# A change to a kernel

A Trainium2 kernel in raw Bass. Each change is traced through the code before it is run; then its result is given, and at the end why.

## The inputs

From the reference program:

~~~python
kernel_name = 'mk_conv_attn_hybrid_d2_conv_nchw256_r4_58e235'
~~~

The reference program's inputs, by name, type and shape:

~~~text
x: float32 [16, 64, 56, 56]
L0_conv_w1: float32 [16, 64, 1, 1]
L0_conv_w2: float32 [16, 16, 3, 3]
L0_conv_w3: float32 [64, 16, 1, 1]
L0_conv_g1: float32 [1, 16, 1, 1]
L0_conv_b1: float32 [1, 16, 1, 1]
L0_conv_g2: float32 [1, 16, 1, 1]
L0_conv_b2: float32 [1, 16, 1, 1]
L0_conv_g3: float32 [1, 64, 1, 1]
L0_conv_b3: float32 [1, 64, 1, 1]
L1_attn_Wqkv: float32 [64, 192]
L1_attn_Wproj: float32 [64, 64]
L1_attn_bproj: float32 [64]
L1_ffn_gate_w: float32 [64, 8]
L1_ffn_gate_b: float32 [8]
L1_ffn_w1: float32 [8, 64, 256]
L1_ffn_b1: float32 [8, 256]
L1_ffn_w2: float32 [8, 256, 64]
L1_ffn_b2: float32 [8, 64]
~~~

## The kernel

This version passes the check below. Parts that the changes do not touch are left out, as marked.

~~~python
from contextlib import ExitStack
import concourse.bass as bass
from concourse import mybir
ALU = mybir.AluOpType
ACT = mybir.ActivationFunctionType
# ... lines 6 to 11 stand in the diff
PIX = H * W
TOK = NIMG * PIX
CB = 16
NQ = 4
HC = 448
RPC = HC // W
# ... lines 18 to 21 left out
VW = HD + 1
NB = 7
GT = 2 * NB
GW = NB * P
NG = TOK // (GT * P)
E, F = 8, 256
CAP = -(-5 * TOK // (4 * E))
TPE = -(-CAP // (2 * P)) * 2
# ... lines 30 to 40 stand in the diff
        image, pixel = divmod(start + at, PIX)
        n = min(length - at, PIX - pixel)
        out.append((image, pixel, at, n))
        at += n
    return out
def spread(a, axis, count):
    a = a.unsqueeze(axis)
    shape = list(a.shape)
    shape[axis] = count
    return a.broadcast_to(shape)
# ... lines 51 to 56 left out
def conv_stage(nc, n):
    with ExitStack() as ctx:
        def sb(name, shape, dt=F32):
            return ctx.enter_context(nc.sbuf_tensor(name, shape, dt))
        def sem(name):
            return ctx.enter_context(nc.semaphore(name))
# ... lines 63 to 69 left out
        w1f = sb("w1f", [P, 32])
        w1s = sb("w1s", [P, 32], BF16)
        w2f = sb("w2f", [P, 9, P])
# ... lines 73 to 92 left out
        ones = sb("ones", [P, P])
        junk = sb("empty_rows", [P, 16, ROW])
        zero = sb("zero_rows", [P, 16, CIN])
        c1 = sb("c1", [P, 3, P])
        pmod = sb("pmod", [P, 1])
        ps = [ctx.enter_context(nc.psum_tensor(f"cps{i}", [P, 512], F32)) for i in range(4)]
        psT = [ctx.enter_context(nc.psum_tensor(f"cpt{i}", [P, NB * P], BF16)) for i in range(2)]
        psG = ctx.enter_context(nc.psum_tensor("cpg", [P, 512], F32))
        psS = ctx.enter_context(nc.psum_tensor("cpsm", [P, 512], F32))
        xin = [sem(f"x_in{i}") for i in range(XR)]
        w_in, zeroed, iot, cst = sem("w_in"), sem("w_zeroed"), sem("iota_done"), sem("consts")
# ... lines 104 to 110 left out
        def _(sp):
# ... lines 112 to 242 left out
            def link(ins):
                step[0] += 1
                ins.then_inc(bn_step, 1)
                dve.wait_ge(bn_step, step[0])
# ... lines 247 to 318 left out
def build(nc, a):
    with ExitStack() as ctx:
        def sb(name, shape, dt=F32):
            return ctx.enter_context(nc.sbuf_tensor(name, shape, dt))
        def sem(name):
            return ctx.enter_context(nc.semaphore(name))
        n = Net(a)
        n.slots = nc.dram_tensor("slots", (SLOTS, ROW), F32, kind="Internal").ap()
        n.y_tok = nc.dram_tensor("y_tok", (TOK, CIN), F32, kind="Internal").ap()
# ... lines 328 to 333 stand in the diff
        n.part_b = sb("part_b", [P, CIN], BF16)
        n.mask = sb("mask", [P, 2, HEADS, WIN], BF16)
# ... lines 336 to 339 left out
        n.gate = sb("gate", [P, 2 * E])
        n.bp = sb("bp", [3, 4 * P], BF16)
        n.ones3 = sb("ones3", [3, P], BF16)
        n.gate_b = sb("gate_b", [P, E])
# ... lines 344 to 350 stand in the diff
        expert_stage(nc, n)
def const_stage(nc, n):
    with ExitStack() as ctx:
        def sb(name, shape, dt=F32):
            return ctx.enter_context(nc.sbuf_tensor(name, shape, dt))
        def sem(name):
            return ctx.enter_context(nc.semaphore(name))
        brow = sb("brow", [1, 2, P])
        bpart = sb("bpart", [1, 3, 4, P], BF16)
        z, s, dz, w_in, d, moved = sem("k_memsets"), sem("k_selects"), sem("k_zeroed"), sem("k_weights"), sem("k_dve"), sem("k_moved")
        block = ctx.enter_context(nc.Block())
        @block.vector
        def _(dve):
# ... lines 364 to 368 left out
            for part in range(3):
                ins = dve.tensor_copy(bpart[:, part, 0, :], brow[:, 0, :])
# ... lines 371 to 383 left out
        def _(sp):
            sp.wait_ge(dz, 3)
            for j in range(2):
# ... lines 387 to 391 left out
                sp.dma_start(brow[:, 0, r], n.b_proj).then_inc(w_in, 16)
            sp.dma_start(n.gate_b[:, :], n.gate_bias.broadcast_to([P, n.gate_bias.shape[1]])).then_inc(moved, 16)
            sp.wait_ge(d, 18)
            for part in range(3):
                sp.dma_start(n.bp[part:part + 1, :], bpart[:, part, :, :].rearrange("o r c -> o (r c)")).then_inc(moved, 16)
            sp.wait_ge(moved, 16 * 4)
        @block.gpsimd
        def _(pool):
            def select(out, pattern, op, base, mult, fill):
                select.k += 1
                pool.affine_select(out=out, in_=out, compare_op=op, fill=fill, base=base, pattern=pattern,
# ... lines 403 to 414 stand in the diff
                select(m, [[0, 2], [0, HEADS], [-1, WIN]], ALU.is_ge, 0, 1, NEG)
                select(m, [[0, 2], [0, HEADS], [1, WIN]], ALU.is_ge, RADIUS, -1, NEG)
# ... lines 417 to 436 left out
def attention_stage(nc, n):
    with ExitStack() as ctx:
        def sb(name, shape, dt=F32):
            return ctx.enter_context(nc.sbuf_tensor(name, shape, dt))
        def sem(name):
            return ctx.enter_context(nc.semaphore(name))
        xg = sb("xg", [P, GW])
# ... lines 444 to 449 stand in the diff
        kx = sb("kx", [P, 2, HEADS, GW])
        vs = sb("vs", [P, NB, 2, 2, 2, HD])
# ... lines 452 to 457 left out
        rl = sb("rl", [P, 2, 2 * HEADS])
        sx = sb("sx", [P, 6, GT])
# ... lines 460 to 475 stand in the diff
        O = [ctx.enter_context(nc.psum_tensor(f"O{i}", [P, 512], F32)) for i in range(2)]
        M = [ctx.enter_context(nc.psum_tensor(f"M{i}", [P, 512], F32)) for i in range(3)]
        x_in, s_in, const = sem("x_in"), sem("s_in"), sem("a_const")
        s_ready, s_max, s_sub, s_exp = sem("s_ready"), sem("s_max"), sem("s_sub"), sem("s_exp")
        pt_ready, pt_copied, o_ready, o_recip, o_done = (sem("pt_ready"), sem("pt_copied"), sem("o_ready"),
                                                         sem("o_recip"), sem("o_done"))
        ready = {op: sem(f"{op}_ready") for op in ("t", "rank", "ot", "xt", "pr", "q", "k", "v", "zt", "gate")}
        taken = {op: sem(f"{op}_taken") for op in ("t", "rank", "ot", "xt", "pr", "q", "kd", "ka", "v", "zt", "gate")}
        ln = {(w, k): sem(f"{w}_{k}") for w in ("x", "z") for k in ("sum", "mean", "centered", "square", "sum2", "var", "rstd", "norm")}
# ... lines 485 to 496 stand in the diff
            return 0 <= i - 1 < NG
        def has_r(i):
            return 0 <= i - 2 < NG
        def chunk(c):
            b0, nb = CHUNKS[c]
            return b0, nb, nb * P
        plan, last = {}, [None, None, None]
        turn = 0
        for i in BODIES:
            for op in ORDER:
                part = part_of(op)
# ... lines 508 to 510 left out
                bank = turn % 3
# ... lines 512 to 530 left out
        def _(sp):
# ... lines 532 to 547 left out
        def _(pe):
# ... lines 549 to 553 left out
            def t(g, c):
                b0, nb, w = chunk(c)
                bank = free(f"t{c}", g)
# ... lines 557 to 559 left out
                for b in range(nb):
# ... lines 561 to 563 left out
                    for part in range(3):
                        mm = pe.matmul(out, s2g[:, cols], n.w3p[:, part, :], start=False, stop=(part == 2))
                mm.then_inc(ready["t"], 1)
            def transposed(op, src, g, c, wait):
                b0, nb, w = chunk(c)
# ... lines 569 to 652 left out
            for i in BODIES:
                for s in range(NB):
                    B = i * NB + s
# ... lines 656 to 692 left out
        def _(act):
# ... lines 694 to 704 left out
            def take(op, g, c, dst, wait=None):
                b0, nb, w = chunk(c)
# ... lines 707 to 712 left out
            for i in BODIES:
                for s in range(NB):
                    B = i * NB + s
# ... lines 716 to 738 left out
                    if s == 4 and has_x(i):
                        if i >= 1:
                            act.wait_ge(s_ready, i * NB)
                        for c in range(2):
                            b0, nb, w = chunk(c)
                            act.wait_ge(ready["q"], 2 * (i + 1) + c + 1)
                            for j in range(2):
                                ins = act.activation(qT[:, (i + 1) % 2, j, b0 * P:b0 * P + w],
# ... lines 747 to 749 left out
                        b0, nb, w = chunk(1)
                        act.wait_ge(ready["k"], 2 * (i + 1) + 2)
                        for h in range(HEADS):
                            ins = act.activation(kx[:, (i + 1) % 2, h, b0 * P:b0 * P + w], bank_of("k1", i + 1)[:, 0:w],
                                                 ACT.Copy, scale=n.hmask[:, h:h + 1])
                        ins.then_inc(taken["ka"], 1)
                    if s == 5:
                        if has_z(i):
                            act.wait_ge(ln["z", "centered"], i)
                            if has_x(i):
                                act.wait_ge(ln["x", "sum2"], i + 2)
                            else:
                                act.wait_ge(ln["z", "sum2"], i - 1)
                            act.activation(sq[:, :, :, :], xn[:, :, :, :], ACT.Square).then_inc(ln["z", "square"], 1)
                        if has_x(i):
                            for c in range(2):
                                take("v", i + 1, c,
# ... lines 767 to 772 stand in the diff
                        act.wait_ge(r_step, R_STEPS * (i - 2) + 3)
                        act.activation(lw[:, 0, :, :], lw[:, 0, :, :], ACT.Exp).then_inc(r_exp, 1)
        @block.vector
        def _(dve):
# ... lines 777 to 782 left out
            def ln_mean(w, src, st, g):
                dve.wait_ge(ln[w, "rstd"], g)
                dve.tensor_reduce(st[:, 0, :].rearrange("p (b j) -> p b j", j=2), src, AX.X, ALU.add)\
                    .then_inc(ln[w, "sum"], 1)
                dve.wait_ge(ln[w, "sum"], g + 1)
                dve.wait_ge(ln[w, "norm"], g)
                dve.tensor_scalar(st[:, 1, :], st[:, 0, :], 1.0 / CIN, None, ALU.mult).then_inc(ln[w, "mean"], 1)
            def ln_var(w, st, g):
                dve.wait_ge(ln[w, "square"], g + 1)
                dve.tensor_reduce(st[:, 2, :].rearrange("p (b j) -> p b j", j=2), sq[:, :, :, :], AX.X, ALU.add)\
                    .then_inc(ln[w, "sum2"], 1)
                dve.wait_ge(ln[w, "sum2"], g + 1)
                dve.tensor_scalar(st[:, 3, :], st[:, 2, :], 1.0 / CIN, LN_EPS, ALU.mult, ALU.add)\
                    .then_inc(ln[w, "var"], 1)
            def t_clip(g):
# ... lines 798 to 817 stand in the diff
                src = spread(bank_of("k0", g)[:, 0:w], 1, HEADS)
                dve.tensor_tensor(kx[:, g % 2, :, b0 * P:b0 * P + w], src,
                                  spread(n.hmask[:, :], 2, w), ALU.mult).then_inc(taken["kd"], 1)
            step = [0]
            def link(ins):
                step[0] += 1
                ins.then_inc(r_step, 1)
                dve.wait_ge(r_step, step[0])
# ... lines 826 to 832 left out
            def route_b(g):
# ... lines 834 to 837 left out
                link(dve.tensor_tensor(lw[:, 0, :, :], L, spread(top, 2, E), ALU.subtract))
                link(dve.tensor_tensor(lw[:, 1, :, :], lw[:, 1, :, :], spread(n.em8[:, :], 1, GT), ALU.mult))
                link(dve.tensor_reduce(rt[:, 1, :], lw[:, 1, :, :], AX.X, ALU.min))
                link(dve.tensor_tensor(ohf[:, :, :], spread(n.em8[:, :], 1, GT),
                                       spread(rt[:, 1, :], 2, E), ALU.is_equal))
# ... lines 843 to 851 stand in the diff
                def by_expert(a):
                    return a.rearrange("p (b j e) -> p e j b", b=NB, j=2)
                def ordered(a):
                    return a.rearrange("p e (j b) -> p e j b", j=2)
                link(dve.tensor_copy(flat4(cnt), by_expert(bank[:, GT * E:2 * GT * E])))
# ... lines 857 to 863 left out
                dve.tensor_tensor(flat4(sd), by_expert(bank[:, 0:GT * E]), flat4(cnt), ALU.add).then_inc(taken["rank"], 1)
# ... lines 865 to 868 left out
                link(dve.tensor_tensor(rt[:, 4, :], rt[:, 4, :], rt[:, 3, :], ALU.add))
                link(dve.tensor_scalar(rt[:, 5, :], rt[:, 1, :], float(ES), float(E * ES), ALU.mult, ALU.add))
                if g >= 2:
                    dve.wait_ge(scat[g % 2], 16 * GT * (g // 2))
                dve.tensor_tensor(dest[:, g % 2, :, :], rt[:, 5, :].rearrange("p (b j) -> p b j", j=2),
# ... lines 874 to 885 stand in the diff
                if b == 0 and g >= 2:
                    dve.wait_ge(ready["ot"], 2 * (g - 1))
# ... lines 888 to 890 left out
                dve.reciprocal(rl[:, B % 2, :], o[:, :, HD]).then_inc(o_recip, 1)
                dve.wait_ge(o_recip, B + 1)
                dve.tensor_tensor(ob[:, g % 2, b, :, :], o[:, :, 0:HD], spread(rl[:, B % 2, :], 2, HD),
                                  ALU.mult).then_inc(o_done, 1)
            for i in BODIES:
                for s in range(NB):
                    B = i * NB + s
# ... lines 898 to 920 left out
                    if s == 2 and has_x(i):
                        ln_var("x", sx, i + 1)
                    if s == 3 and has_z(i):
                        residual(i - 1)
                    if s == 4 and has_x(i):
                        keys(i + 1)
# ... lines 927 to 934 stand in the diff
            pool.iota(ids[:, :, :], [[P, NB], [GW, 2]], base=0, channel_multiplier=1,
                      allow_small_or_imprecise_dtypes=True).then_inc(ids_step, 1)
            pool.wait_ge(ids_step, 2)
            for hh in range(2):
# ... lines 939 to 962 stand in the diff
                                   spread(st[:, 4, :].rearrange("p (b j) -> p b j", j=2), 3, CIN),
# ... lines 964 to 974 stand in the diff
                    if s == 0 and has_x(i):
                        center("x", i + 1, xn, sx)
                    if s == 2 and has_x(i):
                        scale("x", i + 1, xn, sx)
                    if s == 3 and has_z(i):
                        center("z", i - 1, xn, sz)
                    if s == 5 and has_z(i):
# ... lines 982 to 988 stand in the diff
    with ExitStack() as ctx:
        def sb(name, shape, dt=F32):
# ... lines 991 to 1073 stand in the diff
                        sp.dma_start(n.out[image, :, pixel:pixel + m],
                                     out[64 * j:64 * j + 64, g % 2, at:at + m]).then_inc(stored[g % 2], 16)
            for q in range(2):
                sp.wait_ge(stored[q], 16 * sum(n_out[q::2]))
# ... lines 1078 to 1231 stand in the diff
    import numpy as _np
    import concourse.bacc as _bacc
    from concourse import mybir as _mybir
    from concourse.bass_utils import run_bass_kernel_spmd as _run
    a = _np.asarray
    arrays = {
# ... lines 1238 to 1242 left out
        "g3": a(L0_conv_g3).reshape(1, CIN),
        "b3": a(L0_conv_b3).reshape(1, CIN),
        "w_qkv": a(L1_attn_Wqkv),
        "w_proj": a(L1_attn_Wproj),
        "b_proj": a(L1_attn_bproj).reshape(1, CIN),
# ... lines 1248 to 1256 stand in the diff
    aps = {k: nc.dram_tensor(f"in_{k}", v.shape, _mybir.dt.from_np(v.dtype), kind="ExternalInput").ap()
           for k, v in arrays.items()}
    aps["out"] = nc.dram_tensor("out_0", (NIMG, CIN, PIX), F32, kind="ExternalOutput").ap()
# ... lines 1260 to 1262 left out
~~~

## The check

Each version is built for the chip and then run in the instruction-level simulator with its race detector on. The run must end, and the outputs must be finite and agree with the reference within bounds. A version can fail by a data race, a semaphore race, a deadlock, NaN or inf, wrong values, a read of memory that it has not written, or a refusal by the build. The simulator fills memory that was never written with NaN and refuses most reads of bytes that still belong to an earlier tile.

## Change 1, to the kernel above

~~~diff
--- before.py
+++ after.py
@@ -6,6 +6,7 @@
 AX = mybir.AxisListType
 F32 = mybir.dt.float32
 BF16 = mybir.dt.bfloat16
+F16 = mybir.dt.float16
 I32 = mybir.dt.int32
 P = 128
 NIMG, CIN, H, W = 16, 64, 56, 56
@@ -30,11 +31,10 @@
 ES = TPE * P
 SLOTS = E * ES
 NOWHERE = 1048576.0
-ROW = CIN + 4
-RP, RI, RM, RS = CIN, CIN + 1, CIN + 2, CIN + 3
+ROW = CIN + 2
+RP, RI = CIN, CIN + 1
 CHUNKS = ((0, 4), (4, 3))
 BN_EPS = LN_EPS = 1e-5
-FLT_MAX = 3.4028235e38
 def pieces(start, length):
     out, at = [], 0
     while at < length:
@@ -328,6 +328,7 @@
         n.s2_dram = nc.dram_tensor("s2_dram", (NIMG, CB, PIX), BF16, kind="Internal").ap()
         n.ident = sb("ident", [P, P])
         n.ident_b = sb("ident_b", [P, P], BF16)
+        n.ident_h = sb("ident_h", [P, P], F16)
         n.mhalf = sb("minus_half", [P, CIN])
         n.pcol = sb("pcol", [P, 4])
         n.w3p = sb("w3p", [33, 3, P], BF16)
@@ -344,7 +345,7 @@
         n.tri = sb("tri", [P, P], BF16)
         n.ones_b = sb("ones_b", [P, P], BF16)
         n.em8 = sb("em8", [P, E])
-        n.t2 = sb("t2", [P, NG, NB, 2, ROW])
+        n.t2 = sb("t2", [P, NG, NB, 2, CIN])
         const_stage(nc, n)
         conv_stage(nc, n)
         attention_stage(nc, n)
@@ -403,12 +404,12 @@
                                    channel_multiplier=mult).then_inc(s, 1)
                 pool.wait_ge(s, select.k)
             select.k = 0
-            ts = [(n.ident[:, :], 0.0), (n.ident_b[:, :], 0.0), (n.mhalf[:, :], -0.5), (n.mask[:, :, :, :], 0.0),
+            ts = [(n.ident[:, :], 0.0), (n.ident_b[:, :], 0.0), (n.ident_h[:, :], 0.0), (n.mhalf[:, :], -0.5), (n.mask[:, :, :, :], 0.0),
                   (n.hmask[:, :], 1.0), (n.tri[:, :], 1.0), (n.ones_b[:, :], 1.0), (n.pcol[:, :], 1.0), (n.jmask[:, :], 1.0)]
             for t, v in ts:
                 pool.memset(t, v).then_inc(z, 1)
             pool.wait_ge(z, len(ts))
-            for t in (n.ident, n.ident_b):
+            for t in (n.ident, n.ident_b, n.ident_h):
                 select(t[:, :], [[-1, P]], ALU.not_equal, 0, 1, 1.0)
             for w in range(2):
                 m = n.mask[64 * w:64 * w + 64, :, :, :]
@@ -444,6 +445,7 @@
         s2g = sb("s2g", [33, GW], BF16)
         xn = sb("xn", [P, NB, 2, CIN])
         sq = sb("sq", [P, NB, 2, CIN])
+        xrow = sb("xrow", [P, 2, NB, 2, ROW])
         xnT = sb("xnT", [P, GW])
         actT = sb("actT", [P, GW])
         qT = sb("qT", [P, 2, 2, GW])
@@ -460,16 +462,15 @@
         sz = sb("sz", [P, 6, GT])
         lg = sb("lg", [P, GT, E])
         lw = sb("lw", [P, 2, GT, E])
-        rt = sb("rt", [P, 8, GT])
+        sd = lw[:, 1, :, :].rearrange("p t e -> p (t e)").rearrange("p (e t) -> p e t", e=E)
+        rt = sb("rt", [P, 6, GT])
         oh = sb("oh", [P, GT, E], BF16)
         ohf = sb("ohf", [P, GT, E])
         cnt = sb("cnt", [P, E, GT])
         inc = sb("inc", [P, E, GT])
-        sd = sb("sd", [P, E, GT])
         notfirst = sb("notfirst", [P, E, GT])
         carry = sb("carry", [P, E])
         ids = sb("ids", [P, NB, 2])
-        szk = sb("szk", [P, 2, 2, GT])
         dest = sb("dest", [P, 2, NB, 2], I32)
         S = [ctx.enter_context(nc.psum_tensor(f"S{i}", [P, 512], F32)) for i in range(2)]
         PT = ctx.enter_context(nc.psum_tensor("PT", [P, 512], F32))
@@ -485,12 +486,12 @@
         v_sw, v_built = sem("v_swapped"), sem("v_built")
         logit, r_step, r_exp, ranked, ids_step, scat = (sem("logit"), sem("r_step"), sem("r_exp"), sem("ranked"),
                                                         sem("ids_step"), [sem("scattered0"), sem("scattered1")])
-        rank_q = sem("rank_wanted")
-        kept = sem("z_stats_kept")
+        rank_q, numbered = sem("rank_wanted"), sem("numbered")
+        high, low = sem("high_parts"), sem("low_parts")
         block = ctx.enter_context(nc.Block())
         NBLK = NG * NB
         BODIES = range(-1, NG + 2)
-        R_STEPS = 21
+        R_STEPS = 19
         def has_x(i):
             return i + 1 < NG
         def has_z(i):
@@ -767,6 +768,11 @@
                                      lambda b0, nb, w: vs[:, b0:b0 + nb, :, :, :, :].rearrange("p b j r h d -> p (b j r h d)"),
                                      (v_built, 4 * (i + 1)) if c == 0 else None)
                     if s == 6 and has_z(i):
+                        act.wait_ge(ln["z", "norm"], i)
+                        if i >= 3:
+                            act.wait_ge(scat[(i - 1) % 2], 16 * GT * ((i - 1) // 2))
+                        act.activation(xrow[:, (i - 1) % 2, :, :, 0:CIN // 2].bitcast(F16), xn[:, :, :, :],
+                                       ACT.Copy).then_inc(high, 1)
                         for c in range(2):
                             take("zt", i - 1, c, cols(actT), (ready["pr"], 2 * i))
                     if s == 0 and has_r(i):
@@ -798,20 +804,20 @@
                 for c in range(2):
                     b0, nb, w = chunk(c)
                     dve.wait_ge(ready["t"], 2 * g + c + 1)
-                    dve.tensor_scalar(n.t2[:, g, b0:b0 + nb, :, 0:CIN],
+                    dve.tensor_scalar(n.t2[:, g, b0:b0 + nb, :, :],
                                       bank_of(f"t{c}", g)[:, 0:w].rearrange("p (b j c) -> p b j c", j=2, c=CIN),
                                       -1.0, 1.0, ALU.max, ALU.min).then_inc(taken["t"], 1)
                 dve.wait_ge(taken["t"], 2 * g + 2)
-                ln_mean("x", n.t2[:, g, :, :, 0:CIN], sx, g)
+                ln_mean("x", n.t2[:, g, :, :, :], sx, g)
             def residual(g):
                 for c in range(2):
                     b0, nb, w = chunk(c)
                     dve.wait_ge(ready["pr"], 2 * g + c + 1)
-                    tt = n.t2[:, g, b0:b0 + nb, :, 0:CIN]
+                    tt = n.t2[:, g, b0:b0 + nb, :, :]
                     dve.tensor_tensor(tt, bank_of(f"pr{c}", g)[:, 0:w].rearrange("p (b j c) -> p b j c", j=2, c=CIN),
                                       tt, ALU.add).then_inc(taken["pr"], 1)
                 dve.wait_ge(taken["pr"], 2 * g + 2)
-                ln_mean("z", n.t2[:, g, :, :, 0:CIN], sz, g)
+                ln_mean("z", n.t2[:, g, :, :, :], sz, g)
             def keys(g):
                 b0, nb, w = chunk(0)
                 dve.wait_ge(ready["k"], 2 * g + 1)
@@ -843,9 +849,7 @@
                 dve.tensor_copy(oh[:, :, :], ohf[:, :, :]).then_inc(rank_q, 1)
                 dve.wait_ge(r_exp, g + 1)
                 link(dve.tensor_reduce(rt[:, 2, :], lw[:, 0, :, :], AX.X, ALU.add))
-                link(dve.reciprocal(n.t2[:, g, :, :, RP], rt[:, 2, :].rearrange("p (b j) -> p b j", j=2)))
-                link(dve.tensor_copy(n.t2[:, g, :, :, RM], sz_keep(g, 0)))
-                link(dve.tensor_copy(n.t2[:, g, :, :, RS], sz_keep(g, 1)))
+                link(dve.reciprocal(xrow[:, g % 2, :, :, RP], rt[:, 2, :].rearrange("p (b j) -> p b j", j=2)))
             def route_c(g):
                 dve.wait_ge(ready["rank"], g + 1)
                 bank = bank_of("rank", g)
@@ -874,12 +878,10 @@
                                   rt[:, 4, :].rearrange("p (j b) -> p b j", j=2), ALU.add).then_inc(ranked, 1)
             def flat4(t):
                 return t[:, :, :].rearrange("p e (j b) -> p e j b", j=2)
-            def sz_keep(g, k):
-                return szk[:, g % 2, k, :].rearrange("p (b j) -> p b j", j=2)
-            def keep(g):
-                dve.wait_ge(ln["z", "rstd"], g + 1)
-                dve.tensor_copy(szk[:, g % 2, 0, :], sz[:, 1, :]).then_inc(kept, 1)
-                dve.tensor_copy(szk[:, g % 2, 1, :], sz[:, 4, :]).then_inc(kept, 1)
+            def low_parts(g):
+                dve.wait_ge(high, g + 1)
+                dve.tensor_tensor(xrow[:, g % 2, :, :, CIN // 2:CIN].bitcast(F16), xn[:, :, :, :],
+                                  xrow[:, g % 2, :, :, 0:CIN // 2].bitcast(F16), ALU.subtract).then_inc(low, 1)
             def norm(B):
                 g, b = divmod(B, NB)
                 dve.wait_ge(o_ready, B + 1)
@@ -927,8 +929,7 @@
                     if s == 5 and has_z(i):
                         ln_var("z", sz, i - 1)
                     if s == 6 and has_z(i):
-                        dve.wait_ge(ln["z", "rstd"], i)
-                        keep(i - 1)
+                        low_parts(i - 1)
         @block.gpsimd
         def _(pool):
             pool.memset(vb[:, :, :, :, :, :, :], 0.0).then_inc(ids_step, 1)
@@ -939,24 +940,21 @@
                 pool.memset(vb[64 * hh:64 * hh + 64, :, :, :, :, hh, HD:VW].rearrange("p w b j r o -> p (w b j r) o"),
                             1.0).then_inc(ids_step, 1)
             pool.wait_ge(ids_step, 4)
-            for g in range(NG):
-                pool.tensor_scalar(n.t2[:, g, :, :, RI], ids[:, :, :], float(g * GT * P), None, ALU.add).then_inc(ids_step, 1)
-            pool.wait_ge(ids_step, 4 + NG)
             def center(w, g, dst, st):
                 pool.wait_ge(ln[w, "mean"], g + 1)
                 if w == "z":
                     pool.wait_ge(ready["xt"], 2 * min(g + 3, NG))
                 elif g >= 3:
                     pool.wait_ge(ready["zt"], 2 * (g - 2))
+                    pool.wait_ge(low, g - 2)
                 if w == "z" and g >= 1:
                     pool.wait_ge(ready["zt"], 2 * g)
-                pool.tensor_tensor(dst[:, :, :, :], n.t2[:, g, :, :, 0:CIN],
+                    pool.wait_ge(low, g)
+                pool.tensor_tensor(dst[:, :, :, :], n.t2[:, g, :, :, :],
                                    spread(st[:, 1, :].rearrange("p (b j) -> p b j", j=2), 3, CIN),
                                    ALU.subtract).then_inc(ln[w, "centered"], 1)
             def scale(w, g, dst, st):
                 pool.wait_ge(ln[w, "var"], g + 1)
-                if w == "z":
-                    pool.wait_ge(kept, 2 * g)
                 pool.tensor_tensor(st[:, 4, :], st[:, 3, :], n.mhalf[:, 0:GT], ALU.pow).then_inc(ln[w, "rstd"], 1)
                 pool.wait_ge(ln[w, "rstd"], g + 1)
                 pool.tensor_tensor(dst[:, :, :, :], dst[:, :, :, :],
@@ -964,11 +962,16 @@
                                    ALU.mult).then_inc(ln[w, "norm"], 1)
             def scatter(g, lo, hi):
                 if lo == 0:
+                    if g >= 2:
+                        pool.wait_ge(scat[g % 2], 16 * GT * (g // 2))
+                    pool.tensor_scalar(xrow[:, g % 2, :, :, RI], ids[:, :, :], float(g * GT * P), None,
+                                       ALU.add).then_inc(numbered, 1)
+                    pool.wait_ge(numbered, g + 1)
                     pool.wait_ge(ranked, g + 1)
                 for k in range(lo, hi):
                     b, j = divmod(k, 2)
                     pool.indirect_dma_start(n.slots, bass.IndirectOffsetOnAxis(ap=dest[:, g % 2, b, j:j + 1], axis=0),
-                                            n.t2[:, g, b, j, :], None, bounds_check=SLOTS - 1,
+                                            xrow[:, g % 2, b, j, :], None, bounds_check=SLOTS - 1,
                                             oob_is_err=False).then_inc(scat[g % 2], 16)
             for i in BODIES:
                 for s in range(NB):
@@ -982,7 +985,8 @@
                         scale("z", i - 1, xn, sz)
                     if has_r(i):
                         lo, hi = {1: (0, 2), 2: (2, 5), 3: (5, 8), 4: (8, 11), 5: (11, 12), 6: (12, 14)}.get(s, (0, 0))
-                        scatter(i - 2, lo, hi)
+                        if hi > lo:
+                            scatter(i - 2, lo, hi)
             for q in range(2):
                 pool.wait_ge(scat[q], 16 * GT * ((NG + 1 - q) // 2))
 def expert_stage(nc, n):
@@ -991,83 +995,88 @@
             return ctx.enter_context(nc.sbuf_tensor(name, shape, dt))
         def sem(name):
             return ctx.enter_context(nc.semaphore(name))
-        PPE = TPE // 2
-        NP = E * PPE
-        RR, YR = 6, 3
-        rows = sb("rows", [P, RR, 2, ROW])
-        xe = sb("xe", [P, 2, 2, CIN])
-        xeT = sb("xeT", [P, 2, P])
-        idx = sb("idx", [P, YR, 2], I32)
-        w1 = sb("w1", [P, 2, F])
-        w2 = sb("w2", [P, 2, 2, CIN])
-        b1 = sb("b1", [P, 2, 2])
-        b2 = sb("b2", [CIN, 2])
-        h = sb("h", [P, 2, 2, 2, P])
-        yT = sb("yT", [CIN, 2, 2 * P])
-        ye = sb("ye", [P, YR, 2, CIN])
-        lim = sb("lim", [P, 2, CIN])
-        bad = sb("bad", [P, 2, 2, CIN], I32)
-        zero = sb("zero", [P, 2, CIN])
-        yt = sb("yt", [P, 3, NB, 2, CIN])
+        QUADS = [(e, e * ES + s * P, min(4, TPE - s)) for e in range(E) for s in range(0, TPE, 4)]
+        NQD, QPE = len(QUADS), -(-TPE // 4)
+        RR, YR, YT = 4, 3, 4
+        rows = sb("rows", [P, RR, 4, ROW])
+        xT = sb("xT", [P, 2, 4 * P], F16)
+        idx = sb("idx", [P, YR, 4], I32)
+        w1f = sb("w1f_e", [P, F])
+        w2f = sb("w2f_e", [P, 2, CIN])
+        w1 = sb("w1_parts", [P, 2, 2, F], F16)
+        w2 = sb("w2_parts", [P, 2, 2, 2, CIN], F16)
+        bf = sb("bias_row", [1, E * (F + CIN)])
+        bp = sb("bias_parts", [1, 2, E * (F + CIN)], F16)
+        bias = sb("bias", [2, E * (F + CIN)], F16)
+        ones = sb("ones2", [2, 4 * P], F16)
+        hh = sb("h_high", [P, 2, 2, 4 * P], F16)
+        hl = sb("h_low", [P, 2, 2, 4 * P], F16)
+        ye = sb("ye", [P, YR, 4, CIN])
+        lim = sb("lim", [P, 4, CIN])
+        bad = sb("bad", [P, 2, 4, CIN], I32)
+        zero = sb("zero", [P, 4, CIN])
+        yt = sb("yt", [P, YT, NB, 2, CIN])
         fin = sb("fin", [P, 2, NB, 2, CIN])
         out = sb("out", [P, 2, GW])
-        A = [ctx.enter_context(nc.psum_tensor(f"A{i}", [P, 512], F32)) for i in range(2)]
-        Hh = [[ctx.enter_context(nc.psum_tensor(f"H{i}{u}", [P, 512], F32)) for u in range(2)] for i in range(2)]
-        Y = ctx.enter_context(nc.psum_tensor("Y", [P, 512], F32))
-        Z = ctx.enter_context(nc.psum_tensor("Z", [P, 512], F32))
+        A = [ctx.enter_context(nc.psum_tensor(f"A{i}", [P, 1024], F16)) for i in range(2)]
+        Hb = [[ctx.enter_context(nc.psum_tensor(f"H{i}{c}", [P, 512], F32)) for c in range(2)] for i in range(2)]
+        Y = [ctx.enter_context(nc.psum_tensor(f"Y{i}", [P, 512], F32)) for i in range(2)]
         row_in = [sem(f"row_in{k}") for k in range(RR)]
-        w_in = [sem("ew_in0"), sem("ew_in1")]
-        xe_done, xt_ready, xt_taken = sem("xe_done"), sem("xeT_ready"), sem("xeT_taken")
-        h_ready, h_act, h_dve = sem("h_ready"), sem("h_act"), sem("h_dve")
-        y_ready, y_taken, z_ready, z_step, y_full = sem("y_ready"), sem("y_taken"), sem("z_ready"), sem("z_step"), sem("y_full")
-        idx_done, idx_zero = sem("idx_done"), sem("zeroed")
+        w_in, w_split, b_in, b_split, b_moved = sem("ew_in"), sem("w_split"), sem("b_in"), sem("b_split"), sem("b_moved")
+        xt_ready, xt_taken = sem("xT_ready"), sem("xT_taken")
+        h_ready, hh_done, hl_done = sem("h_ready"), sem("hh_done"), sem("hl_done")
+        y_ready, y_taken, y_checked, y_full = sem("y_ready"), sem("y_taken"), sem("y_checked"), sem("y_full")
+        idx_done, zeroed = sem("idx_done"), sem("zeroed")
         sent = [sem(f"sent{k}") for k in range(YR)]
-        all_sent = sem("all_sent")
-        yt_in = [sem(f"yt_in{k}") for k in range(3)]
+        yt_in = [sem(f"yt_in{k}") for k in range(YT)]
         summed, o_ready, o_taken = sem("summed"), sem("out_ready"), sem("out_taken")
         stored = [sem("stored0"), sem("stored1")]
         block = ctx.enter_context(nc.Block())
-        Z_STEPS = 6
         def n_sent(k, upto):
-            return 32 * len(range(k, upto, YR))
+            return 16 * sum(QUADS[g][2] for g in range(k, upto, YR))
         n_out = [sum(len(pieces((2 * g + j) * GW, GW)) for j in range(2)) for g in range(NG)]
         @block.sync
         def _(sp):
             def weights(e):
-                q = e % 2
+                if e >= 1:
+                    sp.wait_ge(w_split, 4 * e)
                 for u in range(2):
-                    sp.dma_start(w1[64 * u:64 * u + 64, q, :], n.e_w1[e]).then_inc(w_in[q], 16)
-                sp.dma_start(w2[:, q, :, :], n.e_w2[e].rearrange("(c f) d -> f c d", c=2)).then_inc(w_in[q], 16)
-                sp.dma_start(b1[:, q, :], n.e_b1[e]).then_inc(w_in[q], 16)
-                sp.dma_start(b2[:, q:q + 1], n.e_b2[e]).then_inc(w_in[q], 16)
+                    sp.dma_start(w1f[64 * u:64 * u + 64, :], n.e_w1[e]).then_inc(w_in, 16)
+                sp.dma_start(w2f[:, :, :], n.e_w2[e].rearrange("(c f) d -> f c d", c=2)).then_inc(w_in, 16)
+            def load_rows(g):
+                e, s0, nt = QUADS[g]
+                if g >= RR:
+                    sp.wait_ge(y_taken, g - RR + 1)
+                    sp.wait_ge(idx_done, g - RR + 1)
+                sp.dma_start(rows[:, g % RR, 0:nt, :],
+                             n.slots[s0:s0 + nt * P, :].rearrange("(p u) d -> p u d", u=nt)
+                             ).then_inc(row_in[g % RR], 16)
+            sp.dma_start(bf[:, 0:E * F], n.e_b1).then_inc(b_in, 16)
+            sp.dma_start(bf[:, E * F:], n.e_b2).then_inc(b_in, 16)
             weights(0)
-            for g in range(NP):
-                e, k = divmod(g, PPE)
-                if k == 2 and e + 1 < E:
-                    if e >= 1:
-                        sp.wait_ge(y_taken, e * PPE)
-                        sp.wait_ge(h_dve, e * PPE)
+            load_rows(0)
+            sp.wait_ge(b_split, 2)
+            for part in range(2):
+                sp.dma_start(bias[part:part + 1, :], bp[:, part, :]).then_inc(b_moved, 16)
+            for g in range(1, NQD):
+                e, k = divmod(g, QPE)
+                load_rows(g)
+                if k == 4 and e + 1 < E:
                     weights(e + 1)
-                if g >= RR:
-                    sp.wait_ge(z_step, Z_STEPS * (g - RR) + 1)
-                    sp.wait_ge(idx_done, g - RR + 1)
-                sp.dma_start(rows[:, g % RR, :, :],
-                             n.slots[g * 2 * P:(g + 1) * 2 * P, :].rearrange("(u p) d -> p u d", p=P)
-                             ).then_inc(row_in[g % RR], 16)
             for k in range(YR):
-                sp.wait_ge(sent[k], n_sent(k, NP))
+                sp.wait_ge(sent[k], n_sent(k, NQD))
             def load(g):
-                if g >= 3:
-                    sp.wait_ge(summed, g - 2)
+                if g >= YT:
+                    sp.wait_ge(summed, g - YT + 1)
                 for j in range(2):
-                    sp.dma_start(yt[:, g % 3, :, j, :],
+                    sp.dma_start(yt[:, g % YT, :, j, :],
                                  n.y_tok[(2 * g + j) * GW:(2 * g + j + 1) * GW, :].rearrange("(b p) d -> p b d", p=P)
-                                 ).then_inc(yt_in[g % 3], 16)
-            load(0)
-            load(1)
+                                 ).then_inc(yt_in[g % YT], 16)
+            for g in range(YT - 1):
+                load(g)
             for g in range(NG):
-                if g + 2 < NG:
-                    load(g + 2)
+                if g + YT - 1 < NG:
+                    load(g + YT - 1)
                 sp.wait_ge(o_taken, 2 * g + 2)
                 for j in range(2):
                     for image, pixel, at, m in pieces((2 * g + j) * GW, GW):
@@ -1078,154 +1087,161 @@
         @block.tensor
         def _(pe):
             def turn(g):
-                pe.wait_ge(xe_done, 2 * g + 2)
+                nt = QUADS[g][2]
+                pe.wait_ge(row_in[g % RR], 16 * (g // RR + 1))
                 if g >= 2:
                     pe.wait_ge(xt_taken, g - 1)
-                pe.transpose(A[g % 2][:, 0:P], xe[:, g % 2, :, :].rearrange("p u c -> p (u c)"), n.ident[:, :])\
-                    .then_inc(xt_ready, 1)
+                for u in range(nt):
+                    mm = pe.transpose(A[g % 2][:, u * P:(u + 1) * P], rows[:, g % RR, u, 0:CIN].bitcast(F16),
+                                      n.ident_h[:, :])
+                mm.then_inc(xt_ready, 1)
             def first(g):
-                q = (g // PPE) % 2
-                if g % PPE == 0:
-                    pe.wait_ge(w_in[q], 80 * (g // PPE // 2 + 1))
+                e, _, nt = QUADS[g]
+                w = nt * P
+                if g % QPE == 0:
+                    pe.wait_ge(w_split, 4 * e + 4)
+                if g == 0:
+                    pe.wait_ge(zeroed, 2)
+                    pe.wait_ge(b_moved, 32)
                 pe.wait_ge(xt_taken, g + 1)
+                for c in range(2):
+                    if g >= 2:
+                        pe.wait_ge(hl_done, 2 * (g - 2) + c + 1)
+                    at = e * F + c * P
+                    bank = Hb[g % 2][c][:, 0:w]
+                    pe.matmul(bank, bias[:, at:at + P], ones[:, 0:w], start=True, stop=False)
+                    for part in range(2):
+                        mm = pe.matmul(bank, w1[:, e % 2, part, c * P:(c + 1) * P], xT[:, g % 2, 0:w],
+                                       start=False, stop=(part == 1))
+                    mm.then_inc(h_ready, 1)
+            def second(g):
+                e, _, nt = QUADS[g]
+                bank = Y[g % 2]
                 if g >= 2:
-                    pe.wait_ge(h_act, g - 1)
-                    pe.wait_ge(h_dve, g - 1)
-                for u in range(2):
-                    for c in range(2):
-                        mm = pe.matmul(Hh[g % 2][u][:, c * P:(c + 1) * P], w1[64 * u:64 * u + 64, q, c * P:(c + 1) * P],
-                                       xeT[64 * u:64 * u + 64, g % 2, :], start=True, stop=True)
-                mm.then_inc(h_ready, 1)
-            def second(g):
-                q = (g // PPE) % 2
-                pe.wait_ge(h_act, g + 1)
-                pe.wait_ge(h_dve, g + 1)
-                if g >= 1:
-                    pe.wait_ge(y_taken, g)
+                    pe.wait_ge(y_taken, g - 1)
+                at = E * F + e * CIN
+                pe.matmul(bank[:, 0:nt * CIN].rearrange("p (u c) -> p u c", c=CIN), ones[:, 0:P],
+                          spread(bias[:, at:at + CIN], 1, nt), start=True, stop=False, skip_group_check=True)
                 for c in range(2):
-                    mm = pe.matmul(Y[0:CIN, 0:2 * P], w2[:, q, c, :], h[:, g % 2, :, c, :],
-                                   start=(c == 0), stop=(c == 1))
+                    pe.wait_ge(hl_done, 2 * g + c + 1)
+                    for u in range(nt):
+                        for h in (hh, hl):
+                            for part in range(2):
+                                mm = pe.matmul(bank[:, u * CIN:(u + 1) * CIN], h[:, g % 2, c, u * P:(u + 1) * P],
+                                               w2[:, e % 2, part, c, :], start=False, stop=(c == 1 and part == 1 and h is hl),
+                                               skip_group_check=True)
                 mm.then_inc(y_ready, 1)
-            def back(g):
-                pe.wait_ge(y_taken, g + 1)
-                if g >= 1:
-                    pe.wait_ge(z_step, Z_STEPS * (g - 1) + 1)
-                for u in range(2):
-                    mm = pe.transpose(Z[:, u * CIN:(u + 1) * CIN], yT[:, g % 2, u * P:(u + 1) * P],
-                                      n.ident[0:CIN, 0:CIN])
-                mm.then_inc(z_ready, 1)
-            for k in range(-2, NP + 1):
-                if k + 2 < NP:
+            for k in range(-2, NQD):
+                if k + 2 < NQD:
                     turn(k + 2)
-                if 0 <= k + 1 < NP:
+                if 0 <= k + 1 < NQD:
                     first(k + 1)
-                if 0 <= k < NP:
+                if 0 <= k:
                     second(k)
-                if 0 <= k - 1:
-                    back(k - 1)
             for g in range(NG):
                 pe.wait_ge(summed, g + 1)
                 for c, (b0, nb) in enumerate(CHUNKS):
-                    if g >= 1:
-                        pe.wait_ge(o_taken, 2 * g - 1 + c)
+                    if g >= 2:
+                        pe.wait_ge(o_taken, 2 * (g - 2) + c + 1)
                     for b in range(nb):
-                        mm = pe.transpose(A[c][:, b * P:(b + 1) * P],
+                        mm = pe.transpose(Hb[g % 2][c][:, b * P:(b + 1) * P],
                                           fin[:, g % 2, b0 + b, :, :].rearrange("p j c -> p (j c)"), n.ident[:, :])
                     mm.then_inc(o_ready, 1)
         @block.scalar
         def _(act):
-            for k in range(-2, NP):
-                if k + 2 < NP:
+            for k in range(-2, NQD):
+                if k + 2 < NQD:
                     g = k + 2
+                    w = QUADS[g][2] * P
                     act.wait_ge(xt_ready, g + 1)
                     if g >= 2:
-                        act.wait_ge(h_ready, g - 1)
-                    act.activation(xeT[:, g % 2, :], A[g % 2][:, 0:P], ACT.Copy).then_inc(xt_taken, 1)
-                if 0 <= k + 1 < NP:
+                        act.wait_ge(h_ready, 2 * (g - 1))
+                    act.activation(xT[:, g % 2, 0:w], A[g % 2][:, 0:w], ACT.Copy).then_inc(xt_taken, 1)
+                if 0 <= k + 1 < NQD:
                     g = k + 1
-                    q = (g // PPE) % 2
-                    act.wait_ge(h_ready, g + 1)
-                    if g >= 2:
-                        act.wait_ge(y_ready, g - 1)
+                    w = QUADS[g][2] * P
                     for c in range(2):
-                        ins = act.activation(h[:, g % 2, 0, c, :], Hh[g % 2][0][:, c * P:(c + 1) * P], ACT.Relu,
-                                             bias=b1[:, q, c:c + 1])
-                    ins.then_inc(h_act, 1)
-                if 0 <= k:
-                    q = (k // PPE) % 2
-                    act.wait_ge(y_ready, k + 1)
-                    if k >= 2:
-                        act.wait_ge(z_ready, k - 1)
-                    act.activation(yT[:, k % 2, :], Y[0:CIN, 0:2 * P], ACT.Identity,
-                                   bias=b2[:, q:q + 1]).then_inc(y_taken, 1)
+                        act.wait_ge(h_ready, 2 * g + c + 1)
+                        if g >= 2 and c == 0:
+                            act.wait_ge(y_ready, g - 1)
+                        act.activation(hh[:, g % 2, c, 0:w], Hb[g % 2][c][:, 0:w], ACT.Relu).then_inc(hh_done, 1)
             for g in range(NG):
+                if g >= 2:
+                    act.wait_ge(stored[g % 2], 16 * sum(n_out[g % 2:g:2]))
                 for c, (b0, nb) in enumerate(CHUNKS):
                     act.wait_ge(o_ready, 2 * g + c + 1)
-                    if g >= 2 and c == 0:
-                        act.wait_ge(stored[g % 2], 16 * sum(n_out[g % 2:g:2]))
-                    act.activation(out[:, g % 2, b0 * P:(b0 + nb) * P], A[c][:, 0:nb * P], ACT.Copy).then_inc(o_taken, 1)
+                    act.activation(out[:, g % 2, b0 * P:(b0 + nb) * P], Hb[g % 2][c][:, 0:nb * P],
+                                   ACT.Copy).then_inc(o_taken, 1)
         @block.vector
         def _(dve):
-            dve.memset(zero[:, :, :], 0.0).then_inc(idx_zero, 1)
-            dve.wait_ge(idx_zero, 1)
-            step = [0]
-            def link(ins):
-                step[0] += 1
-                ins.then_inc(z_step, 1)
-                dve.wait_ge(z_step, step[0])
-            for k in range(-2, NP + 1):
-                if k + 2 < NP:
-                    g = k + 2
-                    dve.wait_ge(row_in[g % RR], 16 * (g // RR + 1))
-                    if g >= 2:
-                        dve.wait_ge(xt_ready, g - 1)
-                    for u in range(2):
-                        r = rows[:, g % RR, u, :]
-                        dve.tensor_scalar(xe[:, g % 2, u, :], r[:, 0:CIN], r[:, RM:RM + 1], r[:, RS:RS + 1],
-                                          ALU.subtract, ALU.mult).then_inc(xe_done, 1)
-                if 0 <= k + 1 < NP:
+            dve.memset(zero[:, :, :], 0.0).then_inc(zeroed, 1)
+            dve.memset(ones[:, :], 1.0).then_inc(zeroed, 1)
+            def split_weights(e):
+                q = e % 2
+                dve.wait_ge(w_in, 48 * (e + 1))
+                if e >= 2:
+                    dve.wait_ge(y_ready, (e - 1) * QPE)
+                dve.tensor_copy(w1[:, q, 0, :], w1f[:, :]).then_inc(w_split, 1)
+                dve.tensor_copy(w2[:, q, 0, :, :], w2f[:, :, :]).then_inc(w_split, 1)
+                dve.wait_ge(w_split, 4 * e + 2)
+                dve.tensor_tensor(w1[:, q, 1, :], w1f[:, :], w1[:, q, 0, :], ALU.subtract).then_inc(w_split, 1)
+                dve.tensor_tensor(w2[:, q, 1, :, :], w2f[:, :, :], w2[:, q, 0, :, :], ALU.subtract).then_inc(w_split, 1)
+            dve.wait_ge(b_in, 32)
+            dve.tensor_copy(bp[:, 0, :], bf[:, :]).then_inc(b_split, 1)
+            dve.wait_ge(b_split, 1)
+            dve.tensor_tensor(bp[:, 1, :], bf[:, :], bp[:, 0, :], ALU.subtract).then_inc(b_split, 1)
+            split_weights(0)
+            dve.wait_ge(zeroed, 2)
+            checked = 0
+            for k in range(-1, NQD):
+                if k + 1 < NQD:
                     g = k + 1
-                    q = (g // PPE) % 2
-                    dve.wait_ge(h_ready, g + 1)
-                    if g >= 2:
-                        dve.wait_ge(y_ready, g - 1)
+                    w = QUADS[g][2] * P
+                    if g % QPE == 8 and g // QPE + 1 < E:
+                        split_weights(g // QPE + 1)
                     for c in range(2):
-                        ins = dve.tensor_scalar(h[:, g % 2, 1, c, :], Hh[g % 2][1][:, c * P:(c + 1) * P],
-                                                b1[:, q, c:c + 1], 0.0, ALU.add, ALU.max)
-                    ins.then_inc(h_dve, 1)
-                if 0 <= k - 1:
-                    g = k - 1
-                    r = rows[:, g % RR, :, :]
-                    yy = ye[:, g % YR, :, :]
+                        dve.wait_ge(hh_done, 2 * g + c + 1)
+                        if g >= 2 and c == 0:
+                            dve.wait_ge(y_ready, g - 1)
+                        dve.scalar_tensor_tensor(hl[:, g % 2, c, 0:w], Hb[g % 2][c][:, 0:w], 0.0, hh[:, g % 2, c, 0:w],
+                                                 ALU.max, ALU.subtract).then_inc(hl_done, 1)
+                if 0 <= k:
+                    g = k
+                    nt = QUADS[g][2]
+                    r = rows[:, g % RR, 0:nt, :]
+                    yy = ye[:, g % YR, 0:nt, :]
                     if g >= YR:
                         dve.wait_ge(sent[g % YR], n_sent(g % YR, g))
-                    dve.tensor_copy(idx[:, g % YR, :], r[:, :, RI]).then_inc(idx_done, 1)
-                    dve.wait_ge(z_ready, g + 1)
-                    link(dve.tensor_tensor(yy, Z[:, 0:2 * CIN].rearrange("p (u c) -> p u c", u=2),
-                                           spread(r[:, :, RP], 2, CIN), ALU.mult))
-                    link(dve.tensor_scalar(lim[:, :, :], yy, -FLT_MAX, FLT_MAX, ALU.max, ALU.min))
-                    link(dve.tensor_tensor(bad[:, 0, :, :], yy, lim[:, :, :], ALU.not_equal))
-                    link(dve.tensor_scalar(lim[:, :, :], yy, -1e4, 1e4, ALU.max, ALU.min))
-                    link(dve.tensor_tensor(bad[:, 1, :, :], yy, yy, ALU.not_equal))
-                    link(dve.copy_predicated(yy, bad[:, 0, :, :], lim[:, :, :]))
-                    dve.copy_predicated(yy, bad[:, 1, :, :], zero[:, :, :]).then_inc(y_full, 1)
+                    dve.tensor_copy(idx[:, g % YR, 0:nt], r[:, :, RI]).then_inc(idx_done, 1)
+                    dve.wait_ge(y_ready, g + 1)
+                    dve.tensor_tensor(yy, Y[g % 2][:, 0:nt * CIN].rearrange("p (u c) -> p u c", c=CIN),
+                                      spread(r[:, :, RP], 2, CIN), ALU.mult).then_inc(y_taken, 1)
+                    dve.wait_ge(y_taken, g + 1)
+                    dve.tensor_scalar(bad[:, 0, 0:nt, :], yy, 0.0, 0.0, ALU.mult, ALU.not_equal).then_inc(y_checked, 1)
+                    dve.tensor_scalar(lim[:, 0:nt, :], yy, -1e4, 1e4, ALU.max, ALU.min).then_inc(y_checked, 1)
+                    dve.tensor_tensor(bad[:, 1, 0:nt, :], yy, yy, ALU.not_equal).then_inc(y_checked, 1)
+                    dve.wait_ge(y_checked, checked + 3)
+                    dve.copy_predicated(yy, bad[:, 0, 0:nt, :], lim[:, 0:nt, :]).then_inc(y_checked, 1)
+                    checked += 4
+                    dve.wait_ge(y_checked, checked)
+                    dve.copy_predicated(yy, bad[:, 1, 0:nt, :], zero[:, 0:nt, :]).then_inc(y_full, 1)
             for g in range(NG):
-                dve.wait_ge(yt_in[g % 3], 32 * (g // 3 + 1))
+                dve.wait_ge(yt_in[g % YT], 32 * (g // YT + 1))
                 if g >= 2:
                     dve.wait_ge(o_ready, 2 * (g - 1))
-                dve.tensor_tensor(fin[:, g % 2, :, :, :], n.t2[:, g, :, :, 0:CIN], yt[:, g % 3, :, :, :],
+                dve.tensor_tensor(fin[:, g % 2, :, :, :], n.t2[:, g, :, :, :], yt[:, g % YT, :, :, :],
                                   ALU.add).then_inc(summed, 1)
         @block.gpsimd
         def _(pool):
-            for g in range(NP):
+            for g in range(NQD):
                 pool.wait_ge(y_full, g + 1)
                 pool.wait_ge(idx_done, g + 1)
-                for u in range(2):
+                for u in range(QUADS[g][2]):
                     pool.indirect_dma_start(n.y_tok, bass.IndirectOffsetOnAxis(ap=idx[:, g % YR, u:u + 1], axis=0),
                                             ye[:, g % YR, u, :], None, bounds_check=TOK - 1,
                                             oob_is_err=False).then_inc(sent[g % YR], 16)
             for k in range(YR):
-                pool.wait_ge(sent[k], n_sent(k, NP))
+                pool.wait_ge(sent[k], n_sent(k, NQD))
 def kernel(x, L0_conv_w1, L0_conv_w2, L0_conv_w3, L0_conv_g1, L0_conv_b1, L0_conv_g2, L0_conv_b2, L0_conv_g3,
            L0_conv_b3, L1_attn_Wqkv, L1_attn_Wproj, L1_attn_bproj, L1_ffn_gate_w, L1_ffn_gate_b, L1_ffn_w1,
            L1_ffn_b1, L1_ffn_w2, L1_ffn_b2):
@@ -1248,9 +1264,9 @@
         "gate_w": a(L1_ffn_gate_w),
         "gate_bias": a(L1_ffn_gate_b).reshape(1, E),
         "e_w1": a(L1_ffn_w1),
-        "e_b1": a(L1_ffn_b1).reshape(E, 2, P).transpose(0, 2, 1),
+        "e_b1": a(L1_ffn_b1).reshape(1, E * F),
         "e_w2": a(L1_ffn_w2),
-        "e_b2": a(L1_ffn_b2).reshape(E, CIN, 1),
+        "e_b2": a(L1_ffn_b2).reshape(1, E * CIN),
     }
     arrays = {k: _np.ascontiguousarray(v) for k, v in arrays.items()}
     nc = _bacc.Bacc("TRN2", target_bir_lowering=False, num_devices=1)
~~~

### Trace

1. Hunks, in order.
- Constants: `F16` is new; `ROW` goes 68 to 66; RM, RS and FLT_MAX go.
- Build: `ident_h` is added; `t2` shrinks to 64 columns.
- Const: `ident_h` joins the memset and select lists.
- Attention buffers: new `xrow`; `sd` becomes a view of `lw[:,1]`; `rt` 8 to 6; `szk` goes; semaphores `numbered`, `high`, `low` replace `kept`; R_STEPS 21 to 19.
- Attention code: ACT writes high halves, DVE `low_parts`, Pool numbers rows per scatter, `if hi > lo`.
- Expert stage: rewritten with quads, fp16 parts, and banks A, Hb, Y.
- Host: the biases become flat rows.

2. Const. `pool.wait_ge(z, len(ts))` and `select.k` follow the list. The remainder of that stage is left out.

3. Sizes. TOK = 50176, NG = 28, CAP = 7840, TPE = 62, ES = 7936, SLOTS = 63488. QUADS holds 16 per expert, fifteen of 4 tiles and one of 2, so QPE = 16 and NQD = 128; `g // QPE` matches e.

4. xrow layout. `0:CIN // 2` is 32 fp32 words, or 64 fp16 values; words 32:64 hold the low 64; RP = 64, RI = 65. Every byte of a scattered row has a writer: ACT (high), DVE (low, RP), Pool (RI).

5. Can ACT overwrite a row that still scatters? For i=3, g=2, the wait is `scat[0] >= 224`, all 14 DMAs of scatter(0), issued in body 2. For i=28, g=27, the wait is scat[1] >= 224*13, after scatter(25), issued in body 27. No wait points forward, and the count is the full one.

6. RP in `route_b(g)` has no scat wait of its own. `low_parts(g)` came earlier on DVE and waited `high >= g+1`, which ACT posted after its scat wait. RI has its own `scat` wait.

7. Does the scatter see the low part? In body i, s=1, Pool waits `ranked >= i-1`. That increment sits on a DVE instruction after `low_parts(i-2)`, and per the Trainium skill's PSUM page the Vector queue is strict FIFO. For most bodies `center("x", i+1)` has also waited `low >= i-1`. In body 27, with no x, only the ranked path remains; DVE executes the low write in the body before, with many linked steps between. The high part is covered by low.

8. xn reuse. x(g) is centered in body g-1; the last z reader is z(g-3) in body g-2, and `low >= g-2` means that low_parts(g-3) ended. Example: x(3) in body 2 waits low >= 1, posted in body 1. z(g) waits low >= g. High read xn before low.

9. Removed `keep`. Its two reads of sz go with the `kept` wait. Remaining reuse of sz is guarded by `ln_mean` waiting rstd and norm.

10. `if hi > lo` drops the s=0 call, which only waited. At s=1, lo is 0, so `numbered` increments once per g and equals g+1.

11. R_STEPS: two links removed, 21-2 = 19, and the ACT wait at offset +3 lies before them. `sd` over `lw[:,1]`: 8*14 elements both ways. It is written at `flat4(sd)` in route_c, after route_b's reduction of `lw[:,1]`. ACT's Exp touches `lw[:,0]` only. The lines reading sd after that are left out, so whether one writes `lw[:,1]` from a permuted sd cannot be seen. rt indices printed stop at 5.

12. Space. Attention: xrow 7392 + ident_h 256 against t2 6272 + sd 448 + szk 224 + rt 112, a growth of 592 bytes; the total cannot be formed. Expert: about 81.6 KB of its own plus t2 100352 and small constants, under about 212,800. PSUM: A is 2 banks (1024 fp16 = 2 KiB), Hb 4, Y 2, total 8.

13. Expert loads. `load_rows(4)` waits y_taken >= 1 and idx_done >= 1, which cover the RP and RI reads; PE's read of rows precedes y by data flow. In the "(p u)" order a token's row carries its own index, so the permutation is harmless. Weights: one batch of 48 in flight, since `w_split >= 4e` precedes the next; DVE splits expert e at g = 16(e-1)+8, while SP issued it at 16(e-1)+4. For e=2, y_ready >= 16 frees parity 0 after expert 0.

14. PE and ACT. turn(g): fp16 input, identity and output; 4*128 columns fit A. Output partitions 0-63 are high, 64-127 low, and w1 is duplicated on both halves. xT slot: h_ready >= 2(g-1) means that first(g-2) ended. Bias: K=2 on fp16 rows, high plus low, ones written before (`zeroed >= 2`, `b_moved >= 32`).

15. Hb reuse: PE waits hl_done for g-2, c; DVE reads only after hh_done, so ACT and DVE do not meet in that bank. Does PE writing Y collide with DVE? second(g) waits y_taken >= g-1, the read of g-2, on the same parity.

16. Y accumulation. The bias matmul has `start=True` over nt*64 columns; the rest use False. The Trainium skill's PSUM page says that a first_mm matmul clears the bank's bits and sets those it writes, so the later ones add. No second start opens in that bank before y_ready.

17. Deadlock run: PE k=0 does turn(2) on xt_taken >= 1, first(1) on xt_taken >= 2 (ACT at k=-1), second(0) on hl_done 2 (DVE at k=-1). At k=127 only second(127) remains; DVE's last trip waits y_ready 128. No cycle. At start-up SP waits b_split after b_in was issued.

18. DVE. `scalar_tensor_tensor` gives max(H,0)-hh with one PSUM input. `yy*0 != 0` marks inf and NaN; lim and zero follow. The waits on `y_taken` and at checked+3 and checked+4 separate each read-after-write.

19. Empty slots: their fill is left out, but an index NOWHERE = 1048576 exceeds TOK-1 and is dropped.

20. Tail. load(4) waits summed >= 1; yt_in counts 32*(g//4+1). Hb in the tail: PE waits summed, which follows DVE's last hl. o_taken >= 2(g-2)+c+1 and fin's o_ready >= 2(g-1) are right for two slots. ACT waits stored before either chunk.

21. Values. Splitting into two fp16 parts keeps about 22 bits at ordinary magnitudes; b1 index e*F+c*P matches the "(c f)" order of w2.

22. Weighing: no printed line yields a fault. The riskiest new access is the scatter's read of `xrow`, closed by `pool.wait_ge(ranked, g + 1)` behind `low_parts` on DVE and by the `scat` waits for reuse. Residual doubt lies in the unseen readers of `sd`, the attention-stage space and unseen builder rules. The forecast is a pass.

Verdict before the run: it passes the check (chance of passing: 77 in 100).

### Result

The version passed the check.

## Why change 1 passed

A near version failed with a data race:

~~~text
RaceCondition: Single-core race (core 0)
READ(xrow) without proper synchronization with prior op WRITE(xrow) which is Pool instruction #68, but this READ is only synchronized with Pool instructions through #67. The current op is SDMA packets on SWDGE queue 0 (qPoolDynamic) engines 0,1,2,3,4,5,6,7,8,9,10,11,12,13,14,15 (#0 on engine 0).
[cut]
~~~

From that version to this one:

~~~diff
--- before.py
+++ after.py
@@ -986,5 +986,6 @@
                     if has_r(i):
                         lo, hi = {1: (0, 2), 2: (2, 5), 3: (5, 8), 4: (8, 11), 5: (11, 12), 6: (12, 14)}.get(s, (0, 0))
-                        scatter(i - 2, lo, hi)
+                        if hi > lo:
+                            scatter(i - 2, lo, hi)
             for q in range(2):
                 pool.wait_ge(scat[q], 16 * GT * ((NG + 1 - q) // 2))
~~~

The place most likely to break is Pool's numbering of `xrow[:, g % 2, :, :, RI]`, which now sits inside `scatter` under `if lo == 0:`. The lookup `.get(s, (0, 0))` returns (0, 0) at s=0, and the s=1 range (0, 2) also begins at 0. Without a guard both calls run the `tensor_scalar` and increment `numbered`, while each only waits for `numbered` to reach g + 1.

For g=0, the s=0 call brings `numbered` to 1 and waits for 1. The s=1 call writes RI again, but its wait for 1 is already met. The scatter then reads `xrow` while that second write is unordered. From g=1 on, the count starts at 2g, so the wait covers neither write.

The near version's message fits: the SDMA read of `xrow` is ordered through Pool #67 but not after the write, #68. The only printed Pool instruction that writes `xrow` is the RI `tensor_scalar`, so #68 is one of its runs. That it is the repeated write of g=0 is likely, since the message does not name the group.

`if hi > lo:` drops the empty call. One increment per g then remains, and `pool.wait_ge(numbered, g + 1)` names exactly the write before the DMAs. The earlier kernel could make the empty call safely because its `lo == 0` branch held only `pool.wait_ge(ranked, g + 1)`. The deciding rule, that a wait whose count is already met by increments made before a write does not order that write, comes from the code and the message.

The trace in hindsight. The forecast was right. Step 10 decided it: "numbered increments once per g and equals g+1". Its words on the dropped call, "which only waited", hold for the earlier body of `scatter` only. In the new body that call would also run the `tensor_scalar` and increment `numbered`, giving two increments per g. The trace therefore counted the guarded version correctly but missed what the guard prevents. Step 22 is incomplete in the same place: it says that the `ranked` and `scat` waits close the scatter's read of `xrow`, but the RI write is ordered by the `numbered` wait. The near version has the same `ranked` and `scat` waits and still raced.

Step 7 is true but incomplete: bodies 28 and 29, like 27, have no x, and they scatter groups 26 and 27.

Steps 2, 11, 12 and 19 touched left-out lines: the rest of the const stage, the later reads of `sd`, the attention space total, and the fill of empty slots. The pass settles these doubts for the build and the simulator. The chip was not run.

To carry over. When a write with its increment moves into a branch that formerly only waited, count how many calls per group enter the branch, empty ranges included, and check that the wait's target equals the count after the last write.
